# A change to a kernel

A Trainium2 kernel in raw Bass. Each change is traced through the code before it is run; then its result is given, and at the end why.

## The inputs

The reference program's inputs, by name, type and shape:

~~~text
x: float32 [6250, 96]
src: int32 [106250]
dst: int32 [106250]
edge_attr_17: float32 [106250, 17]
edge_attr_96: float32 [106250, 96]
L0_gnn_W1: float32 [96, 17]
L0_gnn_b1: float32 [96]
L0_gnn_W2: float32 [96, 96]
L0_gnn_b2: float32 [96]
L0_gnn_Ws: float32 [96, 96]
L0_gnn_bs: float32 [96]
L0_gnn_Wn: float32 [96, 96]
L0_gnn_bn: float32 [96]
L1_gnn_W_self1: float32 [96, 96]
L1_gnn_W_neigh1: float32 [96, 96]
L1_gnn_b1: float32 [96]
L1_gnn_W_self2: float32 [96, 96]
L1_gnn_W_neigh2: float32 [96, 96]
L1_gnn_b2: float32 [96]
L2_gnn_Wq: float32 [96, 96]
L2_gnn_bq: float32 [96]
L2_gnn_Wk: float32 [96, 96]
L2_gnn_bk: float32 [96]
L2_gnn_We: float32 [96, 96]
L2_gnn_be: float32 [96]
L2_gnn_Wv: float32 [96, 96]
L2_gnn_bv: float32 [96]
L3_gnn_Wl1: float32 [96, 96]
L3_gnn_bl1: float32 [96]
L3_gnn_Wr1: float32 [96, 96]
L3_gnn_Wl2: float32 [96, 96]
L3_gnn_bl2: float32 [96]
L3_gnn_Wr2: float32 [96, 96]
~~~

## The kernel

This version passes the check below. Parts that the changes do not touch are left out, as marked.

~~~python
import concourse.bass as bass
from concourse import mybir
from contextlib import ExitStack
F32 = mybir.dt.float32
BF16 = mybir.dt.bfloat16
I32 = mybir.dt.int32
ALU = mybir.AluOpType
ACT = mybir.ActivationFunctionType
AX = mybir.AxisListType
P = 128
D = 96
ATTR = 17
HEADS = 8
HD = D // HEADS
N = 6250
E = 106250
TILES = -(-N // P)
NP = TILES * P
T = 4
GE = T * P
SLOTS = 4
BODIES = -(-E // (GE * SLOTS))
GROUPS = BODIES * SLOTS
EP = GROUPS * GE
WIN = 64
WIDE = 448
WIDES = NP // WIDE
TILE_LAG = 5
AHEAD = 2
HIGH = D + HEADS
EPS = 1e-5
BLOCK = 16
BLOCKS = P // BLOCK
BT = 3
CODES = BLOCK * TILES
RING = 4
CHUNKS = 4
PIECES = BLOCKS
PIECE_K = [TILES * g // PIECES for g in range(PIECES + 1)]
PARTS = 3
CREDIT = 4
GATED, SAGE, ATTEND = "gated", "sage", "attend"
ROUNDS = [(GATED, "first"), (SAGE, "hidden"), (SAGE, "project"), (ATTEND, "attended"),
          (SAGE, "hidden"), (SAGE, "output")]
LAYER_SRC = {"first": "x", "hidden": "x", "project": "h", "output": "h"}
NORMED = [r for r, (_, n) in enumerate(ROUNDS) if n != "hidden"]
BLENDED = [r for r, (_, n) in enumerate(ROUNDS) if n in ("hidden", "project", "output")]
SUMMED = [2, 5]
HIDDEN = [r for r, (_, n) in enumerate(ROUNDS) if n == "hidden"]
WEIGHTED = [r for r, (k, _) in enumerate(ROUNDS) if k != SAGE]
BUILD = 1
LOADING = [2, 4, 5]
BEFORE = {1: 0, 2: 1, 4: 3, 5: 4}
CODE_STEPS = 5
SERVED = {0: 1, 1: 2, 3: 4, 4: 5}
RUNS = {
    True: dict(edge=WEIGHTED, own=[0], kept=[0, 2, 3], stored=[5], turned=[0, 1, 2, 3, 4]),
    False: dict(edge=list(range(6)), own=[r for r, (_, n) in enumerate(ROUNDS) if n != "attended"],
                kept=[0, 1, 2, 3, 4], stored=[0, 1, 3, 4, 5], turned=[2]),
}
W_NAMES = ["gate2", "self0", "bias0", "neigh0", "selfs1", "neigh1", "selfs2", "neigh2", "edge",
           "key", "value", "query", "selfs4", "neigh4", "selfs5", "neigh5"]
W_COL = {n: i * (D + 1) for i, n in enumerate(W_NAMES)}
W_WIDTH = len(W_NAMES) * (D + 1) + 1
ROUND_W = {1: ("selfs1", "neigh1"), 2: ("selfs2", "neigh2"), 4: ("selfs4", "neigh4"), 5: ("selfs5", "neigh5")}
C_IDENT, C_IOTA, C_WIDE, C_LIMIT = 0, P, P + WIDE, P + WIDE + WIDES
C_EPS = C_LIMIT + BODIES
C_NODE = C_EPS + 1
C_SHIFT = C_NODE + 1
C_CUM = C_SHIFT + TILES * BLOCKS
C_TRI = C_CUM + BLOCKS + 1
C_WIDTH = C_TRI + TILES
def build(nc, x, src, dst, dst_next, pairs, codes, dst_row, base, attr17, attr96, gate1, weights, consts, out):
    with ExitStack() as ctx:
        def sb(name, shape, dt=F32):
            return ctx.enter_context(nc.sbuf_tensor(name, shape, dt))
        def sem(name):
            return ctx.enter_context(nc.semaphore(name))
        table = {r: nc.dram_tensor(f"table{r}", (NP, D), F32).ap() for r in (0, 1, 3, 4)}
        table_kv = nc.dram_tensor("table_kv", (NP, 2 * D), F32).ap()
        table_q = nc.dram_tensor("table_q", (NP, D), F32).ap()
        table_qp = nc.dram_tensor("table_qp", (NP, PARTS * D), BF16).ap()
        matrix = nc.dram_tensor("matrix", (NP, NP), BF16).ap()
        block_starts = nc.dram_tensor("block_starts", (TILES, BLOCKS), I32).ap()
# ... lines 85 to 137 left out
        before = sb("before", [TILES, BLOCKS + 1])
# ... lines 139 to 169 left out
        bank = [ctx.enter_context(nc.psum_tensor(f"bank{i}", [P, 512], F32)) for i in range(8)]
        PRODUCT = [bank[4], bank[5]]
        TURN, NODE = bank[6], bank[7]
# ... lines 173 to 195 left out
        node_made = sem("node_made"); node_kept = sem("node_kept"); table_stored = sem("table_stored")
# ... lines 197 to 203 left out
        chunk_summed = sem("chunk_summed"); folded = sem("folded"); acc_cleared = sem("acc_cleared")
        served_summed = sem("served_summed"); served_kept = sem("served_kept"); y_part_made = sem("y_part_made")
        kv_stored = sem("kv_stored"); q_stored = sem("q_stored")
        ident = con[:, C_IDENT:C_IDENT + P]
        def w(name, k=D + 1, n=D):
            return wts[0:k, W_COL[name]:W_COL[name] + n]
        plan = {}
        def group(r, b, q, of=None, back=0):
            k = (of or plan["edge"]).index(r)
            return b * SLOTS + (k * GROUPS + q + 1 + CREDIT - back)
        def tile(r, j, of=None, back=0):
            k = r if of is None else of.index(r)
            return j + (k * TILES + 1 + CREDIT - back)
        def body(r, b, of=None, back=0):
            k = (of or plan["edge"]).index(r)
            return b + (k * BODIES + 1 - back)
        def block_of(j, g):
            return j * BLOCKS + (g + 1 + CREDIT)
        def hot_of(j, g, i, back=0):
            return j * (BLOCKS * BT) + (g * BT + i + 1 + CREDIT - back)
        def chunk_of(r, j, c=CHUNKS - 1):
            return j * CHUNKS + (BLENDED.index(r) * TILES * CHUNKS + c + 1)
        def loads_of(r, p, half):
            return half * 16 + (LOADING.index(r) * ((TILES + 1 - p) // 2) + 1) * 16
        def y_step(r, j, n):
            return j * 4 + (list(SERVED).index(r) * TILES * 4 + CREDIT + 1 + n)
        def q_part(j, step):
            return j * 5 + (CREDIT + 1 + step)
        def window(r, b, q, v, back=0):
            return b * (SLOTS * WIDES) + v + ((r * GROUPS + q) * WIDES + 1 + CREDIT - back)
        def start(eng, *sems):
            for s in sems:
                eng.sem_inc(s, CREDIT)
        def passed(eng):
            eng.sem_inc(waits_passed[eng.engine], 1)
        def schedule(eng, r, near, groups, nodes):
            if near:
                with eng.Fori(0, TILE_LAG) as b:
                    groups(b, lambda place: None)
                with eng.Fori(TILE_LAG, BODIES) as b:
                    groups(b, lambda place: nodes(place, b - TILE_LAG, b))
                for j in range(BODIES - TILE_LAG, TILES):
                    for place in range(SLOTS + 1):
                        nodes(place, j, BODIES)
            else:
                with eng.Fori(0, BODIES) as b:
                    groups(b, lambda place: None)
                with eng.Fori(0, TILES - 1) as j:
                    for place in range(SLOTS + 1):
                        nodes(place, j, BODIES)
                for place in range(SLOTS + 1):
                    nodes(place, TILES - 1, BODIES)
        def dense(eng, r, step):
            lag = 1 if r == BUILD else 0
            def at(s, parity, half):
                def j(back):
                    if isinstance(s, int) and not 0 <= s - back < TILES:
                        return None
                    n = s - back if isinstance(s, int) else half * 2 + (parity - back)
                    return n, (parity - back) % 2, half + (parity - back) // 2
                step(j, lag)
            for s in range(4):
                at(s, s % 2, s // 2)
            with eng.Fori(2, TILES // 2) as half:
                for parity in range(2):
                    at(half * 2 + parity, parity, half)
            for s in range(TILES - TILES % 2, TILES + lag + 2):
                at(s, s % 2, s // 2)
        def window_starts(eng, b):
            _, starts = nc.values_load_multi_w_load_instructions(
                base_int[0:1, bass.ds(b * SLOTS, SLOTS)], engines=[eng.engine], min_val=0, max_val=NP - WIN)
            return starts
        def either(eng, program):
            eng.wait_ge(ready, 1)
            near = eng.value_load(near_flag[0:1, 0:1], min_val=0, max_val=1)
            with eng.If(near):
                plan.update(RUNS[True])
                program(True)
            with eng.Else():
                plan.update(RUNS[False])
                program(False)
        block = ctx.enter_context(nc.Block())
        @block.sync
        def _(sp):
# ... lines 288 to 299 left out
            def find_starts():
                sp.wait_ge(starts_made, 3)
                sp.dma_start(block_starts, starts_int[:, :]).then_inc(starts_stored, 16)
                sp.wait_ge(starts_stored, 16)
                sp.dma_start(starts_row[:, :], block_starts.rearrange("(o j) b -> o (j b)", o=1)).then_inc(starts_landed, 16)
                sp.wait_ge(starts_landed, 16)
            def build(j, lag):
                if j(0):
                    n, p, half = j(0)
                    if not isinstance(n, int) or n >= 2:
                        sp.wait_ge(code_step, n * CODE_STEPS + (CREDIT - CODE_STEPS))
                    for g in range(0, BLOCKS, 4):
                        _, four = nc.values_load_multi_w_load_instructions(
                            starts_row[0:1, slice(n * BLOCKS + g, n * BLOCKS + g + 4) if isinstance(n, int) else bass.ds(n * BLOCKS + g, 4)],
                            engines=[sp.engine], min_val=0, max_val=2 * EP)
                        for i in range(4):
# ... lines 316 to 319 left out
            def store(n, p, half):
                sp.wait_ge(block_kept, block_of(n, BLOCKS - 1))
                rows_at = slice(n * P, (n + 1) * P) if isinstance(n, int) else bass.ds(n * P, P)
                sp.dma_start(matrix[rows_at, :], strip[p][:, 0:NP]).then_inc(strip_stored[p], 16)
            def load(r):
                def step(j, lag):
                    if not j(0):
                        return
                    n, p, half = j(0)
                    rows_at = slice(n * P, (n + 1) * P) if isinstance(n, int) else bass.ds(n * P, P)
                    for c in range(CHUNKS):
                        if isinstance(n, int) and n < 2:
                            sp.wait_ge(*last_use[r])
                        else:
                            sp.wait_ge(chunk_summed, chunk_of(r, n, c) - 2 * CHUNKS)
                        cols = slice(PIECE_K[2 * c] * P, PIECE_K[2 * c + 2] * P)
                        sp.dma_start(strip[p][:, cols], matrix[rows_at, cols]).then_inc(chunk_landed[p][c], 16)
                return step
            def program(near):
                for r, (kind, _) in enumerate(ROUNDS):
                    if kind == SAGE:
                        if near and r == BUILD:
                            find_starts()
                            dense(sp, r, build)
                            for p in range(2):
                                sp.wait_ge(strip_stored[p], 16 * ((TILES + 1 - p) // 2))
                        elif near:
                            dense(sp, r, load(r))
                        continue
                    if kind == ATTEND:
                        sp.wait_ge(q_stored, 16 * TILES + 16)
                    with sp.Fori(0, BODIES) as b:
                        starts = window_starts(sp, b) if kind == ATTEND and near else None
                        for q in per:
                            if kind == GATED:
                                sp.wait_ge(hidden_summed, group(r, b, q, [0], SLOTS))
                                sp.dma_start(attr_n[q][:, :], attr17[:, bass.ds((b * SLOTS + q) * GE, GE)]).then_inc(attr_landed[q], 16)
                            else:
                                sp.wait_ge(weights_summed, group(r, b, q, WEIGHTED, SLOTS))
                                sp.dma_start(attr_w[q][0:D, :], attr96[:, bass.ds((b * SLOTS + q) * GE, GE)]).then_inc(attr_landed[q], 16)
                                if near:
                                    sp.wait_ge(onehot_t_made, group(r, b, q, [r], SLOTS))
                                    sp.dma_start(dst_wide[q][:, :], dst_row[:, bass.ds((b * SLOTS + q) * GE, GE)].partition_broadcast(WIN)).then_inc(dst_wide_landed[q], 16)
                                    sp.wait_ge(query_summed, group(r, b, q, [r], SLOTS))
                                    sp.dma_start(q_win[q][:, :], table_qp[bass.ds(starts[q], WIN), :]).then_inc(q_win_landed[q], 16)
                sp.wait_ge(table_stored, 16 * TILES * len(plan["stored"]) + 16)
            either(sp, program)
        @block.gpsimd
        def _(pool):
            def program(near):
                for r in plan["edge"]:
                    kind = ROUNDS[r][0]
                    if kind == ATTEND and near:
                        pool.wait_ge(chunk_summed, chunk_of(r - 1, TILES - 1))
                        nc.gpsimd.memset(acc[:, :], 0.0).then_inc(acc_cleared, 1)
                    if kind == ATTEND:
                        pool.wait_ge(kv_stored, 16 * TILES + 16)
                        pool.wait_ge(q_stored, 16 * TILES + 16)
                    elif r:
                        pool.wait_ge(table_stored, 16 * TILES * (plan["stored"].index(r - 1) + 1) + 16)
                    width = 2 * D if kind == ATTEND else D
                    with pool.Fori(0, BODIES) as b:
                        for q in per:
                            pool.wait_ge(idx_staged, group(r, b, q))
                            passed(pool)
                            for t in range(T):
                                pool.indirect_dma_start(
                                    out=rows[q][:, t * width:(t + 1) * width], out_offset=None, in_=gathered_from[r],
                                    in_offset=bass.IndirectOffsetOnAxis(ap=staged[q][:, t:t + 1], axis=0),
                                ).then_inc(rows_landed[q], 16)
                            if kind == ATTEND and not near:
                                pool.wait_ge(products_made, group(r, b, q, [r], 1))
                                passed(pool)
                                for t in range(T):
                                    pool.indirect_dma_start(
                                        out=q_rows[:, t * D:(t + 1) * D], out_offset=None, in_=table_q,
                                        in_offset=bass.IndirectOffsetOnAxis(ap=staged_dst[q][:, t:t + 1], axis=0),
                                    ).then_inc(q_rows_landed, 16)
            either(pool, program)
        @block.scalar
        def _(act):
            start(act, idx_staged, exp_made, acc_staged, acc_zeroed, x_staged,
                  x_turn_made, root_made, node_kept, new_turn_made, kvq_made, block_kept, served_kept)
            for s in (table_stored, kv_stored, q_stored):
                act.sem_inc(s, 16)
            def at(j, size):
                return slice(j * size, (j + 1) * size) if isinstance(j, int) else bass.ds(j * size, size)
            def deviation(r, j):
                if r in NORMED:
                    act.wait_ge(moments_made, tile(r, j, NORMED))
                    act.wait_ge(node_made, tile(r, j, back=1))
                    nc.scalar.activation(root[:, :], moments[:, 1:2], ACT.Sqrt, bias=con[:, C_EPS:C_EPS + 1]).then_inc(root_made, 1)
            def keep(r, j, near):
                what = ROUNDS[r][1]
                act.wait_ge(node_made, tile(r, j))
                if r in plan["kept"]:
                    passed(act)
                    kept = hs_all if what == "hidden" else xs_all
                    nc.scalar.copy(kept[:, at(j, D)], new_tile[:, :]).then_inc(node_kept, 1)
                if r in plan["stored"]:
                    k = N - j * P if isinstance(j, int) and what == "output" and j == TILES - 1 else P
                    act.dma_start(stored_to[r][slice(j * P, j * P + k) if isinstance(j, int) else bass.ds(j * P, k), :],
                                  new_tile[0:k, :]).then_inc(table_stored, 16)
            def turn(r, j):
                act.wait_ge(new_turned, tile(r, j, plan["turned"]))
                nc.scalar.copy(new_turn[0:D, :], TURN[0:D, 0:P]).then_inc(new_turn_made, 1)
            def serve(r, j, near):
                if r in SERVED:
                    act.wait_ge(served_summed, tile(r, j, list(SERVED)))
                    act.wait_ge(y_part_made, y_step(r, j, -1))
                    passed(act)
                    nc.scalar.copy(own_all[:, at(j, D)], NODE[:, 0:D])
                    nc.scalar.copy(y_tile[:, :], NODE[:, D:2 * D]).then_inc(served_kept, 1)
                    return
                act.wait_ge(kvq_summed, tile(r, j, [r]))
                act.wait_ge(kv_stored, 16 * j + 16)
                act.wait_ge(q_stored, 16 * j + 16)
                nc.scalar.copy(kvq_tile[:, 0:2 * D], NODE[:, 0:2 * D])
                nc.scalar.mul(kvq_tile[:, 2 * D:3 * D], NODE[:, 2 * D:3 * D], float(HD) ** -0.5).then_inc(kvq_made, 1)
                act.wait_ge(kvq_made, tile(r, j, [r]))
                act.dma_start(table_kv[at(j, P), :], kvq_tile[:, 0:2 * D]).then_inc(kv_stored, 16)
                if not near:
                    act.dma_start(table_q[at(j, P), :], kvq_tile[:, 2 * D:3 * D]).then_inc(q_stored, 16)
            def store_q(j):
                act.wait_ge(q_part_made, q_part(j, 4))
                act.dma_start(table_qp[at(j, P), :], q_parts[:, :, :].rearrange("p k d -> p (k d)")).then_inc(q_stored, 16)
            def strips(r):
                def step(j, lag):
                    for g in range(BLOCKS):
                        done, ready_tile = j(lag + 1), j(lag + 2)
                        if g == 1 and ready_tile and r in plan["turned"]:
                            turn(r, ready_tile[0])
                        if g == 3 and done:
                            deviation(r, done[0])
                        if g == 4 and ready_tile and r in plan["turned"]:
                            serve(r, ready_tile[0], True)
                        if g == 6 and done:
                            keep(r, done[0], True)
                        if r == BUILD and j(0):
                            n, p, half = j(0)
                            if g == 0:
                                if not isinstance(n, int) or n >= 2:
                                    act.wait_ge(chunk_summed, chunk_of(r, n) - 2 * CHUNKS)
                                    act.wait_ge(strip_stored[p], half * 16)
                            act.wait_ge(hot_summed, hot_of(n, g, BT - 1))
                            to = strip[p].rearrange("p (k d) -> p k d", d=P)
                            for h in range(2):
                                ins = nc.scalar.copy(to[:, :, g * BLOCK + h * BLOCK // 2:g * BLOCK + (h + 1) * BLOCK // 2],
                                                     bank[2 * (g % 2) + h][:, 0:CODES // 2].rearrange("p (d k) -> p k d", k=TILES))
                            ins.then_inc(block_kept, 1)
                    if r == 2 and j(lag + 2):
                        store_q(j(lag + 2)[0])
                return step
            def groups(r, near):
                kind = ROUNDS[r][0]
                def run(b, node):
                    for q in per:
                        node(q)
                        n = q + AHEAD
                        act.wait_ge(group_summed, group(r, b, n, back=SLOTS))
                        passed(act)
                        cols = bass.ds((b * SLOTS + n) * T, T)
                        if not near:
                            nc.scalar.copy(staged_dst[n % SLOTS][:, :], dst_idx[:, cols])
                        nc.scalar.copy(staged[n % SLOTS][:, :], src_idx[:, cols]).then_inc(idx_staged, 1)
                        if kind == ATTEND:
                            act.wait_ge(capped_made, group(r, b, q, [r]))
                            act.wait_ge(group_summed, group(r, b, q, back=SLOTS))
                            nc.scalar.activation(msg[q][:, :, D:HIGH], capped[q % 2][:, :, :], ACT.Exp).then_inc(exp_made, 1)
                    node(SLOTS)
                return run
            def nodes(r, near):
                what = ROUNDS[r][1]
                operand = hs_all if LAYER_SRC.get(what) == "h" else xs_all
                def run(place, j, b):
                    cols = slice(j * P, (j + 1) * P) if isinstance(j, int) else bass.ds(j * P, P)
                    feats = slice(j * D, (j + 1) * D) if isinstance(j, int) else bass.ds(j * D, D)
                    if place == 0:
                        act.wait_ge(group_added, group(r, b, 0, back=1))
                        act.wait_ge(node_made, tile(r, j, back=1))
                        passed(act)
                        nc.scalar.copy(acc_tile[:, :], acc[:, cols]).then_inc(acc_staged, 1)
                        if r in plan["own"]:
                            nc.scalar.copy(x_tile[:, :], operand[:, feats]).then_inc(x_staged, 1)
                    if place == 1 and not near:
                        act.wait_ge(acc_staged, tile(r, j, plan["edge"]))
                        passed(act)
                        nc.scalar.copy(acc[:, cols], zeros[0:HIGH, :]).then_inc(acc_zeroed, 1)
                    if place == 1 and r in plan["own"]:
                        act.wait_ge(x_turned, tile(r, j, plan["own"]))
                        nc.scalar.copy(x_turn[0:D, :], TURN[0:D, 0:P]).then_inc(x_turn_made, 1)
                    if place == 3:
                        deviation(r, j)
                    if place == SLOTS:
                        keep(r, j, near)
                        if r in plan["turned"]:
                            turn(r, j)
                            serve(r, j, near)
                return run
            def program(near):
                for q in range(AHEAD):
                    if not near:
                        nc.scalar.copy(staged_dst[q][:, :], dst_idx[:, q * T:(q + 1) * T])
                    nc.scalar.copy(staged[q][:, :], src_idx[:, q * T:(q + 1) * T]).then_inc(idx_staged, 1)
                act.wait_ge(x_landed, 16)
                for r in range(len(ROUNDS)):
                    if r in plan["edge"]:
                        schedule(act, r, near, groups(r, near), nodes(r, near))
                    else:
                        dense(act, r, strips(r))
            either(act, program)
        @block.vector
        def _(dve):
            start(dve, hidden_made, onehot_t_made, q_part_made, onehot_made, msg_made, group_added, key_scaled, products_made, score_summed, score_low,
                  capped_made, wide_rel_made, wide_hot_made, wide_added, degree_made, averaged_made, blended, resid_made, stats_made,
                  moments_made, rstd_made, denom_made, inv_denom_made, attended, node_made,
                  code_step, hot_made, folded, y_part_made)
            nc.vector.memset(zeros[:, :], 0.0)
            nc.vector.memset(x_turn[D:D + 1, :], 1.0)
            nc.vector.memset(new_turn[D:D + 1, :], 1.0)
            for i in range(2):
                nc.vector.memset(hidden[i][D:D + 1, :], 1.0)
            for q in per:
                nc.vector.memset(attr_w[q][D:D + 1, :], 1.0)
                nc.vector.memset(msg[q][:, :, D:D + 1], 1.0)
            nc.vector.memset(worst[:, 6:7], 0.0).then_inc(cleared, 1)
            dve.wait_ge(cleared, 1)
            steps = [0]
            def then(ins):
                steps[0] += 1
                ins.then_inc(prep, 1)
                dve.wait_ge(prep, steps[0])
# ... lines 552 to 556 left out
            then(nc.vector.tensor_copy(dst_f[:, :], dst_idx[:, 0:GROUPS * T]))
            by_body = [P, BODIES, SLOTS * T]
            then(nc.vector.tensor_tensor(rel[:, :].rearrange("p (b t) -> p b t", t=SLOTS * T),
                                         dst_f[:, :].rearrange("p (b t) -> p b t", t=SLOTS * T),
                                         con[:, C_LIMIT:C_LIMIT + BODIES].unsqueeze(2).to_broadcast(by_body), ALU.subtract))
            then(nc.vector.tensor_reduce(worst[:, 0:1], rel[:, :], AX.X, ALU.min))
            then(nc.vector.tensor_tensor(rel[:, :].rearrange("p (g t) -> p g t", t=T),
# ... lines 564 to 583 left out
            iota = con[:, C_IOTA:C_IOTA + WIDE]
            def groups(r, near):
                kind = ROUNDS[r][0]
                high = {GATED: D + 1, SAGE: D, ATTEND: HIGH}[kind]
                def hot(b, q):
                    dve.wait_ge(group_summed, group(r, b, q, back=SLOTS))
                    nc.vector.tensor_tensor(
                        onehot[q][:, :, :], iota[:, 0:WIN].unsqueeze(1).to_broadcast([P, T, WIN]),
                        rel[:, bass.ds((b * SLOTS + q) * T, T)].unsqueeze(2).to_broadcast([P, T, WIN]),
                        ALU.is_equal).then_inc(onehot_made, 1)
                def hide(b, q):
                    dve.wait_ge(hidden_summed, group(r, b, q, [0]))
                    dve.wait_ge(weights_summed, group(r, b, q, WEIGHTED, 2))
                    nc.vector.tensor_scalar(hidden[q % 2][0:D, :], bank[q % 2][0:D, :], wts[0:D, W_WIDTH - 1:W_WIDTH],
                                            0.0, ALU.add, ALU.max).then_inc(hidden_made, 1)
                def hot_t(b, q):
                    dve.wait_ge(dst_wide_landed[q], body(r, b, [r]) * 16)
                    dve.wait_ge(query_summed, group(r, b, q, [r], 2))
                    nc.vector.tensor_scalar(onehot_t[q % 2][:, :], dst_wide[q][:, :], win_node[:, bass.ds(b * SLOTS + q, 1)],
                                            None, ALU.is_equal).then_inc(onehot_t_made, 1)
                def gate(b, q):
                    dve.wait_ge(weights_summed, group(r, b, q, WEIGHTED))
                    dve.wait_ge(rows_landed[q], body(r, b) * (16 * T))
                    dve.wait_ge(group_summed, group(r, b, q, back=SLOTS))
                    nc.vector.tensor_tensor(msg[q][:, :, 0:D], bank[2 + q % 2][:, 0:T * D].rearrange("p (t d) -> p t d", d=D),
                                            rows[q][:, 0:T * D].rearrange("p (t d) -> p t d", d=D),
                                            ALU.mult).then_inc(msg_made, 1)
# ... lines 611 to 638 left out
                def add(b, q, starts):
                    dve.wait_ge(group_summed, group(r, b, q))
                    dve.wait_ge(group_added, group(r, b, q, back=1))
                    at = acc[0:high, bass.ds(starts[q], WIN)]
                    nc.vector.tensor_tensor(at, at, bank[4 + q % 2][0:high, 0:WIN], ALU.add).then_inc(group_added, 1)
                def add_wide(b, q):
                    with dve.Fori(0, WIDES) as v:
                        dve.wait_ge(wide_summed, window(r, b, q, v, 1))
                        nc.vector.tensor_scalar(wide_rel[:, :], dst_f[:, bass.ds((b * SLOTS + q) * T, T)],
# ... lines 648 to 657 left out
                    dve.sem_inc(group_added, 1)
                def run(b, node):
                    starts = window_starts(dve, b) if near else None
                    def ahead(q):
                        if near and kind == ATTEND:
                            hot_t(b, q)
                        if kind == GATED:
                            hide(b, q)
                        if near:
                            hot(b, q)
                    ahead(0)
                    for q in per:
                        if q + 1 < SLOTS:
                            ahead(q + 1)
                        if kind == GATED:
                            gate(b, q)
                        if kind == ATTEND:
                            attend_scores(b, q)
                        if kind == ATTEND and near and q:
                            attend_values(b, q - 1)
                        behind = 2 if kind == ATTEND else 1
                        if near and q >= behind:
                            add(b, q - behind, starts)
                        if not near:
                            if kind == ATTEND:
                                attend_values(b, q)
                            add_wide(b, q)
                        node(q)
                    if near:
                        if kind == ATTEND:
                            attend_values(b, SLOTS - 1)
                            add(b, SLOTS - 2, starts)
                        add(b, SLOTS - 1, starts)
                    node(SLOTS)
                return run
            def nodes(r, near):
                what = ROUNDS[r][1]
                def sums(j, parity=None):
                    one = slice(j, j + 1) if isinstance(j, int) else bass.ds(j, 1)
                    feats = slice(j * D, (j + 1) * D) if isinstance(j, int) else bass.ds(j * D, D)
                    if r in plan["edge"]:
                        dve.wait_ge(node_summed, tile(r, j, plan["edge"]))
# ... lines 700 to 756 left out
                def finish(j):
                    if r in NORMED:
                        dve.wait_ge(root_made, tile(r, j, NORMED))
                        nc.vector.reciprocal(rstd[:, :], root[:, :]).then_inc(rstd_made, 1)
                        dve.wait_ge(rstd_made, tile(r, j, NORMED))
                    stored_now = stored_before(plan["stored"], r, j)
                    dve.wait_ge(table_stored, stored_now)
                    dve.wait_ge(node_kept, kept_before(plan["kept"], r, j))
                    if r in plan["turned"]:
                        dve.wait_ge(new_turned, tile(r, j, plan["turned"], 1))
                    elif near:
                        dve.wait_ge(new_turned, TILES * len(plan["turned"]) + CREDIT)
                    if what == "hidden":
                        nc.vector.tensor_scalar(new_tile[:, :], blend[:, :], 0.0, None, ALU.max).then_inc(node_made, 1)
                    else:
                        nc.vector.tensor_scalar(new_tile[:, :], resid[:, :], moments[:, 0:1], rstd[:, 0:1],
                                                ALU.subtract, ALU.mult).then_inc(node_made, 1)
                def split_q(j):
                    def step(ins, n):
                        ins.then_inc(q_part_made, 1)
                        dve.wait_ge(q_part_made, q_part(j, n))
# ... lines 778 to 784 left out
                    step(nc.vector.tensor_copy(q_parts[:, 2, :], q_rest[:, 1, :]), 4)
                def split_y(j):
                    def step(ins, n):
                        ins.then_inc(y_part_made, 1)
                        dve.wait_ge(y_part_made, y_step(r, j, n))
                    y = y_of[SERVED[r]]
                    part = [y[:, slice((j * PARTS + k) * D, (j * PARTS + k + 1) * D) if isinstance(j, int)
                              else bass.ds(j * (PARTS * D) + k * D, D)] for k in range(PARTS)]
                    dve.wait_ge(served_kept, tile(r, j, list(SERVED)))
                    step(nc.vector.tensor_copy(part[0], y_tile[:, :]), 0)
                    step(nc.vector.tensor_tensor(y_rest[:, :], y_tile[:, :], part[0], ALU.subtract), 1)
                    step(nc.vector.tensor_copy(part[1], y_rest[:, :]), 2)
                    step(nc.vector.tensor_tensor(part[2], y_rest[:, :], part[1], ALU.subtract), 3)
                def served(j):
                    if what == "project":
                        split_q(j)
                    elif r in SERVED:
                        split_y(j)
                def run(place, j, b):
                    if place == 2:
                        sums(j)
                    if place == 3:
                        finish(j)
                    if place == SLOTS and near:
                        served(j)
                run.sums, run.finish, run.served = sums, finish, served
                return run
            def find_starts():
                def then_start(ins, n):
                    ins.then_inc(starts_made, 1)
                    dve.wait_ge(starts_made, n)
                dve.wait_ge(degrees_turned, 1)
                nc.vector.tensor_copy(before[:, :], TURN[0:TILES, 0:BLOCKS + 1]).then_inc(starts_made, 1)
                dve.wait_ge(degrees_turned, 2)
                nc.vector.tensor_copy(tiles_before[:, :], TURN[0:TILES, 0:1]).then_inc(starts_made, 1)
                dve.wait_ge(starts_made, 2)
                nc.vector.tensor_scalar(starts_int[:, :], before[:, 0:BLOCKS], tiles_before[:, 0:1], 2.0, ALU.add,
                                        ALU.mult).then_inc(starts_made, 1)
            def code_edges(n, p, half):
                count = [0]
                def step(ins):
                    count[0] += 1
                    ins.then_inc(code_step, 1)
                    dve.wait_ge(code_step, n * CODE_STEPS + (CREDIT + count[0]))
                edges = pair[p][:, :].rearrange("p (e c) -> p e c", c=2)
                shift = slice(C_SHIFT + n * BLOCKS, C_SHIFT + (n + 1) * BLOCKS) if isinstance(n, int) else bass.ds(n * BLOCKS + C_SHIFT, BLOCKS)
                dve.wait_ge(pair_landed[p], half * (16 * BLOCKS) + 16 * BLOCKS)
                step(nc.vector.tensor_scalar(high_int[:, :], edges[:, :, 0], 7, None, ALU.arith_shift_right))
# ... lines 833 to 839 left out
            def strips(r):
                node = nodes(r, True)
                def step(j, lag):
                    if r == BUILD and j(0):
                        code_edges(*j(0))
                    for g in range(BLOCKS):
                        done, ready_tile = j(lag + 1), j(lag + 2)
                        if g == 0 and done:
                            node.sums(done[0], done[1])
                        if g == 4 and done:
                            node.finish(done[0])
                        if g == 6 and ready_tile:
                            node.served(ready_tile[0])
                        if r == BUILD and j(0):
                            n, p, half = j(0)
                            for i in range(BT):
                                slot, e = (g * BT + i) % RING, g * BT + i
                                dve.wait_ge(hot_summed, hot_of(n, g, i, RING))
                                nc.vector.tensor_scalar(low_hot[slot], con[:, C_IOTA:C_IOTA + P], low[p][:, e:e + 1], None, ALU.is_equal)
                                nc.vector.tensor_scalar(code_hot[slot], code_iota[:, :], code[p][:, e:e + 1], None,
                                                        ALU.is_equal).then_inc(hot_made, 1)
                return step
            def program(near):
                for r in range(len(ROUNDS)):
                    if near and r == BUILD:
                        find_starts()
                    if r not in plan["edge"]:
                        dense(dve, r, strips(r))
                        continue
                    if near:
                        if r:
                            dve.wait_ge(acc_cleared, 1)
                    elif r:
                        dve.wait_ge(acc_zeroed, TILES * r + CREDIT)
                    schedule(dve, r, near, groups(r, near), nodes(r, near))
            either(dve, program)
        @block.tensor
        def _(pe):
            start(pe, hidden_summed, weights_summed, group_summed, query_summed, wide_summed,
                  x_turned, node_summed, new_turned, kvq_summed, hot_summed, served_summed)
            pe.wait_ge(prep, 22)
            nc.tensor.transpose(TURN[0:1, 0:P], worst[:, 6:7], ident).then_inc(worst_turned, 1)
            def groups(r, near):
                kind = ROUNDS[r][0]
                high = {GATED: D + 1, SAGE: D, ATTEND: HIGH}[kind]
                def edge_hidden(b, q):
                    pe.wait_ge(attr_landed[q], body(r, b, WEIGHTED) * 16)
                    pe.wait_ge(hidden_made, group(r, b, q, [0], 2))
                    nc.tensor.matmul(bank[q % 2][0:D, :], w_gate1[:, :], attr_n[q][:, :], start=True,
                                     stop=True).then_inc(hidden_summed, 1)
                def edge_weights(b, q):
                    if kind == GATED:
                        pe.wait_ge(hidden_made, group(r, b, q, [0]))
                        pe.wait_ge(msg_made, group(r, b, q, WEIGHTED, 2))
                        lhs, rhs, to = hidden[q % 2], w("gate2"), bank[2 + q % 2]
                    else:
                        pe.wait_ge(attr_landed[q], body(r, b, WEIGHTED) * 16)
                        pe.wait_ge(key_scaled, group(r, b, q, [r], 2))
                        lhs, rhs, to = attr_w[q], w("edge"), bank[q % 2]
                    for t in range(T):
                        mm = nc.tensor.matmul(to[:, t * D:(t + 1) * D], lhs[:, t * P:(t + 1) * P], rhs, start=True, stop=True)
                    mm.then_inc(weights_summed, 1)
# ... lines 902 to 910 left out
                def summed(q, t):
                    return rows[q][:, t * D:(t + 1) * D] if kind == SAGE else msg[q][:, t, 0:high]
                def have_messages(b, q):
                    if kind == SAGE:
                        pe.wait_ge(rows_landed[q], body(r, b) * (16 * T))
                    else:
                        pe.wait_ge(msg_made, group(r, b, q, WEIGHTED))
# ... lines 918 to 925 left out
                def sum_wide(b, q):
                    have_messages(b, q)
                    passed(pe)
                    with pe.Fori(0, WIDES) as v:
                        pe.wait_ge(wide_hot_made, window(r, b, q, v))
                        pe.wait_ge(wide_added, window(r, b, q, v, 1))
# ... lines 932 to 937 left out
                def ahead(b, q):
                    if kind == GATED:
                        edge_hidden(b, q)
                    if kind == ATTEND:
                        edge_weights(b, q)
                        if near:
                            edge_queries(b, q)
                def run(b, node):
                    ahead(b, 0)
                    for q in per:
                        node(q)
                        if q + 1 < SLOTS:
                            ahead(b, q + 1)
                        if kind == GATED:
                            edge_weights(b, q)
                        if near and kind != SAGE and q:
                            sum_group(b, q - 1)
                        if near and kind == SAGE:
                            sum_group(b, q)
                        if not near:
                            sum_wide(b, q)
                    if near and kind != SAGE:
                        sum_group(b, SLOTS - 1)
                    node(SLOTS)
                return run
            def nodes(r, near):
                what = ROUNDS[r][1]
                def run(place, j, b):
                    if place == 1 and r in plan["own"]:
                        pe.wait_ge(x_staged, tile(r, j, plan["own"]))
                        nc.tensor.transpose(TURN[0:D, 0:P], x_tile[:, :], ident).then_inc(x_turned, 1)
                    if place == 2:
                        pe.wait_ge(acc_staged, tile(r, j, plan["edge"]))
                        pe.wait_ge(node_made, tile(r, j, back=1))
                        if what == "attended":
                            nc.tensor.transpose(NODE[:, 0:HIGH], acc_tile[:, :], ident[0:HIGH, 0:HIGH]).then_inc(node_summed, 1)
                            return
                        pe.wait_ge(x_turn_made, tile(r, j, plan["own"]))
                        if what == "first":
                            nc.tensor.matmul(NODE[:, 0:D + 1], x_turn[:, :], w("self0", n=D + 1), start=True, stop=False)
                            nc.tensor.matmul(NODE[:, 0:D + 1], acc_tile[0:D + 1, :], w("neigh0", n=D + 1), start=False,
                                             stop=True).then_inc(node_summed, 1)
                        else:
                            if what == "project":
                                pe.wait_ge(kvq_made, tile(r, j, [r], 1))
                            own, neigh = ROUND_W[r]
                            nc.tensor.matmul(NODE[:, 0:D], x_turn[:, :], w(own), start=True, stop=True)
                            nc.tensor.matmul(NODE[:, D:2 * D], acc_tile[0:D, :], w(neigh, k=D), start=True,
                                             stop=True).then_inc(node_summed, 1)
                    if place == SLOTS and r in plan["turned"]:
                        turn(r, j)
                        serve(r, j)
                return run
            def turn(r, j):
                pe.wait_ge(node_made, tile(r, j))
                pe.wait_ge(new_turn_made, tile(r, j, plan["turned"], 1))
                nc.tensor.transpose(TURN[0:D, 0:P], new_tile[:, :], ident).then_inc(new_turned, 1)
            def serve(r, j):
                pe.wait_ge(new_turn_made, tile(r, j, plan["turned"]))
                if r in SERVED:
                    pe.wait_ge(served_kept, tile(r, j, list(SERVED), 1))
                    own, neigh = ROUND_W[SERVED[r]]
                    nc.tensor.matmul(NODE[:, 0:D], new_turn[:, :], w(own), start=True, stop=True)
                    nc.tensor.matmul(NODE[:, D:2 * D], new_turn[:, :], w(neigh), start=True, stop=True).then_inc(served_summed, 1)
                    return
                pe.wait_ge(kvq_made, tile(r, j, [r], 1))
                for i, name in enumerate(("key", "value", "query")):
                    mm = nc.tensor.matmul(NODE[:, i * D:(i + 1) * D], new_turn[:, :], w(name), start=True, stop=True)
                mm.then_inc(kvq_summed, 1)
            def find_starts():
                pe.wait_ge(degree_made, TILES + CREDIT)
                nc.tensor.matmul(TURN[0:TILES, 0:BLOCKS + 1], deg_all[:, :], con[:, C_CUM:C_CUM + BLOCKS + 1], start=True,
                                 stop=True).then_inc(degrees_turned, 1)
                pe.wait_ge(starts_made, 1)
                nc.tensor.matmul(TURN[0:TILES, 0:1], con[0:TILES, C_TRI:C_TRI + TILES], before[:, BLOCKS:BLOCKS + 1], start=True,
                                 stop=True).then_inc(degrees_turned, 1)
            def strips(r):
                def build_block(n, p, g):
                    pe.wait_ge(block_kept, block_of(n, g) - 2)
                    for i in range(BT):
                        slot = (g * BT + i) % RING
                        pe.wait_ge(hot_made, hot_of(n, g, i))
                        for h in range(2):
                            mm = nc.tensor.matmul(bank[2 * (g % 2) + h][:, 0:CODES // 2], low_hot[slot],
                                                  code_hot[slot][:, h * CODES // 2:(h + 1) * CODES // 2], start=(i == 0), stop=(i == BT - 1))
                        mm.then_inc(hot_summed, 1)
                def multiply(n, p, half, piece):
                    if piece == 0:
                        if isinstance(n, int) and n == 0:
                            pe.wait_ge(y_part_made, y_step(BEFORE[r], TILES - 1, 3))
                        pe.wait_ge(folded, tile(r, n, BLENDED, 2))
                        if r == BUILD:
                            pe.wait_ge(block_kept, block_of(n, BLOCKS - 1))
                    if r != BUILD and piece % 2 == 0:
                        pe.wait_ge(chunk_landed[p][piece // 2], loads_of(r, p, half))
                    for k in range(PIECE_K[piece], PIECE_K[piece + 1]):
                        mm = nc.tensor.matmul(PRODUCT[p][:, 0:PARTS * D], strip[p][:, k * P:(k + 1) * P],
                                              y_of[r][:, k * PARTS * D:(k + 1) * PARTS * D], start=(k == 0), stop=(k == TILES - 1))
                    if piece % 2:
                        mm.then_inc(chunk_summed, 1)
                def step(j, lag):
                    ready_tile = j(lag + 2) if r in plan["turned"] else None
                    for g in range(PIECES):
                        if r == BUILD and j(0):
                            build_block(j(0)[0], j(0)[1], g)
                        if g == 0 and ready_tile:
                            turn(r, ready_tile[0])
                        if g == 3 and ready_tile:
                            serve(r, ready_tile[0])
                        if j(lag):
                            multiply(*j(lag), g)
                return step
            def program(near):
                for r in range(len(ROUNDS)):
                    if near and r == BUILD:
                        find_starts()
                    if r in plan["edge"]:
                        schedule(pe, r, near, groups(r, near), nodes(r, near))
                    else:
                        dense(pe, r, strips(r))
            either(pe, program)
def before_tile(of, r, j):
    whole = len([k for k in of if k < r]) * TILES
    return j + whole if r in of else whole
def stored_before(of, r, j):
    n = before_tile(of, r, j)
    return n * 16 + 16
def kept_before(of, r, j):
    return before_tile(of, r, j) + CREDIT
def kernel(**inputs):
    import numpy as np
    import concourse.bacc as _bacc
    from concourse.bass_utils import run_bass_kernel_spmd as _run
    v = {k: np.asarray(a) for k, a in inputs.items()}
    f = np.float32
    def by_tile(a, fill):
        a = np.concatenate([a, np.full(EP - E, fill, a.dtype)])
        a = a.reshape(GROUPS * T, P).T
        return np.ascontiguousarray(np.concatenate([a, a[:, :AHEAD * T]], axis=1))
    dst = np.concatenate([v["dst"], np.full(EP - E, NP - 1, v["dst"].dtype)])
    packed = np.zeros((D + 1, W_WIDTH), f)
    def put(name, matrix, bias=None):
        packed[0:D, W_COL[name]:W_COL[name] + D] = matrix
        if bias is not None:
            packed[D, W_COL[name]:W_COL[name] + D] = bias
    put("gate2", v["L0_gnn_W2"].T, v["L0_gnn_b2"])
# ... lines 1084 to 1103 left out
    con[:, C_WIDE:C_WIDE + WIDES] = np.arange(WIDES, dtype=f) * WIDE
    con[:, C_LIMIT:C_LIMIT + BODIES] = (np.arange(BODIES, dtype=f) - (TILE_LAG - 1)) * P
    con[:, C_EPS] = EPS
    con[:, C_NODE] = np.arange(P, dtype=f)
# ... lines 1108 to 1115 left out
    arrays = {
# ... lines 1117 to 1121 left out
        "codes": np.tile(np.arange(CODES, dtype=np.float16), (P, 1)),
# ... lines 1123 to 1131 left out
    args = {n: nc.dram_tensor(f"in_{n}", a.shape, mybir.dt.from_np(a.dtype), kind="ExternalInput").ap()
            for n, a in arrays.items()}
    out = nc.dram_tensor("out_x", (N, D), F32, kind="ExternalOutput").ap()
# ... lines 1135 to 1138 left out
~~~

## The check

Each version is built for the chip and then run in the instruction-level simulator with its race detector on. The run must end, and the outputs must be finite and agree with the reference within bounds. A version can fail by a data race, a semaphore race, a deadlock, NaN or inf, wrong values, a read of memory that it has not written, or a refusal by the build. The simulator fills memory that was never written with NaN and refuses most reads of bytes that still belong to an earlier tile.

## Change 1, to the kernel above

~~~diff
--- before.py
+++ after.py
@@ -236,23 +236,36 @@
                 eng.sem_inc(s, CREDIT)
         def passed(eng):
             eng.sem_inc(waits_passed[eng.engine], 1)
-        def schedule(eng, r, near, groups, nodes):
+        def schedule(eng, r, near, groups, nodes, served):
             if near:
+                def places(j, b):
+                    def run(place):
+                        if not isinstance(j, int) or j:
+                            served(place, j - 1)
+                        nodes(place, j, b)
+                    return run
                 with eng.Fori(0, TILE_LAG) as b:
                     groups(b, lambda place: None)
-                with eng.Fori(TILE_LAG, BODIES) as b:
+                with eng.Fori(TILE_LAG, TILE_LAG + 1) as b:
                     groups(b, lambda place: nodes(place, b - TILE_LAG, b))
+                with eng.Fori(TILE_LAG + 1, BODIES) as b:
+                    groups(b, places(b - TILE_LAG, b))
                 for j in range(BODIES - TILE_LAG, TILES):
                     for place in range(SLOTS + 1):
+                        places(j, BODIES)(place)
+                for place in range(SLOTS + 1):
+                    served(place, TILES - 1)
+            else:
+                def whole(j):
+                    for place in range(SLOTS + 1):
                         nodes(place, j, BODIES)
-            else:
+                    for place in range(SLOTS + 1):
+                        served(place, j)
                 with eng.Fori(0, BODIES) as b:
                     groups(b, lambda place: None)
                 with eng.Fori(0, TILES - 1) as j:
-                    for place in range(SLOTS + 1):
-                        nodes(place, j, BODIES)
-                for place in range(SLOTS + 1):
-                    nodes(place, TILES - 1, BODIES)
+                    whole(j)
+                whole(TILES - 1)
         def dense(eng, r, step):
             lag = 1 if r == BUILD else 0
             def at(s, parity, half):
@@ -443,6 +456,13 @@
             def store_q(j):
                 act.wait_ge(q_part_made, q_part(j, 4))
                 act.dma_start(table_qp[at(j, P), :], q_parts[:, :, :].rearrange("p k d -> p (k d)")).then_inc(q_stored, 16)
+            def served(r, near):
+                def run(place, j):
+                    if r in plan["turned"] and place == 0:
+                        turn(r, j)
+                    if r in plan["turned"] and place == 1:
+                        serve(r, j, near)
+                return run
             def strips(r):
                 def step(j, lag):
                     for g in range(BLOCKS):
@@ -512,9 +532,6 @@
                         deviation(r, j)
                     if place == SLOTS:
                         keep(r, j, near)
-                        if r in plan["turned"]:
-                            turn(r, j)
-                            serve(r, j, near)
                 return run
             def program(near):
                 for q in range(AHEAD):
@@ -524,7 +541,7 @@
                 act.wait_ge(x_landed, 16)
                 for r in range(len(ROUNDS)):
                     if r in plan["edge"]:
-                        schedule(act, r, near, groups(r, near), nodes(r, near))
+                        schedule(act, r, near, groups(r, near), nodes(r, near), served(r, near))
                     else:
                         dense(act, r, strips(r))
             either(act, program)
@@ -805,8 +822,6 @@
                         sums(j)
                     if place == 3:
                         finish(j)
-                    if place == SLOTS and near:
-                        served(j)
                 run.sums, run.finish, run.served = sums, finish, served
                 return run
             def find_starts():
@@ -871,7 +886,9 @@
                             dve.wait_ge(acc_cleared, 1)
                     elif r:
                         dve.wait_ge(acc_zeroed, TILES * r + CREDIT)
-                    schedule(dve, r, near, groups(r, near), nodes(r, near))
+                    node = nodes(r, near)
+                    schedule(dve, r, near, groups(r, near), node,
+                             lambda place, j: node.served(j) if near and place == 3 else None)
             either(dve, program)
         @block.tensor
         def _(pe):
@@ -984,8 +1001,12 @@
                             nc.tensor.matmul(NODE[:, 0:D], x_turn[:, :], w(own), start=True, stop=True)
                             nc.tensor.matmul(NODE[:, D:2 * D], acc_tile[0:D, :], w(neigh, k=D), start=True,
                                              stop=True).then_inc(node_summed, 1)
-                    if place == SLOTS and r in plan["turned"]:
+                return run
+            def served(r, near):
+                def run(place, j):
+                    if r in plan["turned"] and place == 0:
                         turn(r, j)
+                    if r in plan["turned"] and place == 1:
                         serve(r, j)
                 return run
             def turn(r, j):
@@ -1052,7 +1073,7 @@
                     if near and r == BUILD:
                         find_starts()
                     if r in plan["edge"]:
-                        schedule(pe, r, near, groups(r, near), nodes(r, near))
+                        schedule(pe, r, near, groups(r, near), nodes(r, near), served(r, near))
                     else:
                         dense(pe, r, strips(r))
             either(pe, program)
~~~

### Trace

1. The diff, hunk by hunk.
- `schedule` gains `served`. The near form peels one trip, `Fori(TILE_LAG, TILE_LAG + 1)`, then interleaves `served(place, j - 1)` before `nodes(place, j, b)`, and drains with `served(place, TILES - 1)`. The far form runs all places of `nodes`, then all of `served`.
- Scalar gains `served`: `turn` at place 0 and `serve` at place 1. Near, its copies touch TURN, NODE, `new_turn`, `own_all`, `y_tile`, `new_turn_made` and `served_kept`.
- Scalar `nodes` loses `turn`/`serve` at place SLOTS, and its `schedule` call gains an argument.
- Vector loses `served(j)` at place SLOTS and gets `node.served(j)` at place 3, near only. It touches `y_tile`, `y_rest`, the y parts and `y_part_made`.
- Tensor `nodes` loses `turn`/`serve` at SLOTS. The new `served` has them at places 0 and 1, touching TURN, NODE, `new_turned` and, near, `served_summed`. The call is updated.

2. Trip counts. P = 128 gives TILES = 49. E / 2048 gives BODIES = 52. Near: bodies 0..4 have no node work, body 5 does tile 0, and bodies 6..51 do tiles 1..46 with `served` 0..45. The Python tail does j = 47 with served 46 and j = 48 with served 47, then served 48. Every tile is served once, and no index falls below 0. Far: 0..47 in the loop, then 48. The counts agree with `tile(r, j, ...)`.

3. Which rounds use this? Near `edge` is WEIGHTED = [0, 3], and both are in `turned` and in SERVED {0:1, 1:2, 3:4, 4:5}. `own` near is [0] only, so round 3 has no x transpose and no x_turn copy.

4. Can round 0 block, say at j = 10 with served 9? Tensor place 0 is turn(9), waiting `node_made` 9, made at Vector place 3 of the previous body. Scalar place 0 copies TURN to `new_turn`, then stages acc and x for 10. Tensor place 1 is serve(9), which waits `new_turn_made` 9 and `served_kept` 8, then the x transpose waits `x_staged` 10. Scalar place 1 waits `served_summed` 9 and `y_step(r, 9, -1)`, which is all four steps of tile 8, done at Vector place 3 of tile 9. Vector place 3 does split_y(9) after `served_kept` 9, then finish(10) after `root_made` 10 and `new_turned` 9. Scalar's deviation at place 3 needs `moments_made` 10 from place 2. No cycle appears in these printed waits.

5. TURN in round 0. Is turn(9) ordered after Scalar's read of the x transpose of tile 9? Tensor place 2 of tile 9 had `pe.wait_ge(x_turn_made, tile(r, j, plan["own"]))`, so yes. Is the x transpose of 10 after Scalar's read of turn(9)? serve(9), just in front of it on the queue, waits `new_turn_made` 9. Ordered.

6. `new_tile` in both rounds: finish(j) overwrites it after `dve.wait_ge(new_turned, tile(r, j, plan["turned"], 1))`, which is turn(j-1). That transpose now runs at place 0 of j, before place 3. Keep(j-1) is covered by `node_kept`, or by `table_stored` where the round stores. Safe.

7. NODE in round 0. serve(9) writes NODE[:, 0:192], and Scalar reads it into `own_all` and `y_tile` at place 1 of tile 10. Tensor writes NODE again at place 2 of tile 10. What stands between? `acc_staged` 10 no longer helps, because Scalar now issues it at place 0, ahead of the copies. But `x_turn_made` 10 is incremented by the x_turn copy, which follows both NODE copies in Scalar's strict FIFO, and Tensor waits for it at place 2. Round 0 is ordered by that line.

8. NODE in round 3: does anything replace `x_turn_made`? The Tensor lines at place 2 are
`pe.wait_ge(acc_staged, tile(r, j, plan["edge"]))`,
`pe.wait_ge(node_made, tile(r, j, back=1))`,
then `nc.tensor.transpose(NODE[:, 0:HIGH], acc_tile[:, :], ident[0:HIGH, 0:HIGH])` and `return`. The branch `what == "attended"` leaves before the `x_turn_made` wait. Before the change, `acc_staged` for j came after serve(j-1) on Scalar's queue, so it implied that the copies were done. That implication is gone.

9. The tail by hand, j = 47, where no group code lies between places, so no unseen body matters.
- Scalar, place 0: turn(46), then acc copy 47, incrementing `acc_staged` to 1*49 + 47 + 1 + 4 = 101.
- Scalar, place 1: waits `served_summed` for tile 46, then `nc.scalar.copy(own_all[...], NODE[:, 0:D])` and `nc.scalar.copy(y_tile[:, :], NODE[:, D:2 * D]).then_inc(served_kept, 1)`.
- Tensor, place 0: turn(46). Place 1: serve(46), two matmuls into NODE, `served_summed` incremented. Place 2: needs `acc_staged` >= 101, which may already be true, since Scalar's acc copy needs nothing from serve(46). It also needs `node_made` for tile 46, already waited in turn(46). The transpose into NODE[:, 0:104] goes at once.
So once the serve matmul ends, Scalar's reads of columns 0..191 and Tensor's write of columns 0..103 are both free. Tensor's next wait on `served_kept` 46 is in serve(47), one tile later.

10. Could another wait carry the order indirectly? The copies' completion is published by `served_kept` or by later Scalar increments. `served_kept` is waited by Vector at place 3 and by Tensor's next serve, both after the transpose. `node_made` at this value is tile 46's, from Vector before the serve. In the tail `acc_staged` 47 precedes the copies. Nothing closes it. The Trainium skill's PSUM page says a Tensor write and a Scalar read in one bank and quadrant at once are an unarbitrated collision with wrong data, and disjoint columns do not save it.

11. Middle bodies of round 3, briefly. Between Tensor places 1 and 2 lie `ahead(b, 2)` and `sum_group(b, 0)`. The printed waits are `attr_landed[2]`, `key_scaled` two groups back and `msg_made` for group 0, whose exp Scalar issues before its node(1). `edge_queries` and `sum_group` are partly left out, so the middle is not relied on. The tail suffices.

12. A second reader: Vector `sums(47)` reads NODE after `node_summed` 47, which has no order with Scalar's copies either. Its NODE reads are among the left-out lines, so this is secondary.

13. Far form: all of serve(j-1) precedes Scalar's place 0 of j, so `acc_staged` again covers the copies. DVE serves nothing there, as before.

14. Round changes: round 1's `find_starts` overwrites TURN after Tensor's serve(48) waited `new_turn_made`. Fine.

15. Weighing: rounds 0 to 2 offer no earlier fault in the printed lines. In round 3 the transpose into NODE has lost its order against Scalar's served copies, structurally and on every schedule. Wrong numbers would be a consequence, but the race detector should meet the unordered accesses first. The forecast is a data race on NODE.

Verdict before the run: it fails with a data race (chance of passing: 4 in 100).

### Result

The version failed with a data race.

~~~text
PsumBankConflict: PSUM bank conflict (core 0): PE WRITE(bank7) and the earlier Activation READ(bank7) both use PSUM bank 7, partitions 0-31, and nothing orders them: the earlier instruction is Activation instruction #1933 and engine PE is only synchronized with Activation instructions through #1931.
Prior Instruction I-3123 : ACT TensorCopy out=[dt.float32@y_tile_set:[[96, 128], [1, 96]]] in=[dt.float32@bank7_set+96:[[512, 128], [1, 96]]]  update:S[served_kept]++1
Current Instruction I-11274 :  PE Matmult wait:S[node_made]>=R[PE_tmp_11198] out=[dt.float32@bank7_set:[[512, 128], [1, 104]]] in=[dt.float32@con_set:[[1094, 104], [1, 104]], dt.float32@acc_tile_set:[[128, 104], [1, 128]]] start_tensor_calc=True stop_tensor_calc=True is_transpose=True tile_size=(128, 128) tile_position=(0, 0)  update:S[node_summed]++1
~~~

## Trying a fix

Step 8 found it: the PE WRITE is round 3's `NODE[:, 0:HIGH]` transpose, the Activation READ is `y_tile`'s copy, #1933, past #1931. `node_made` waits on a register, so a loop body failed. A near-only `served_kept` wait is needed; far round 3 never increments it.

~~~diff
--- before.py
+++ after.py
@@ -988,4 +988,6 @@
                         pe.wait_ge(node_made, tile(r, j, back=1))
                         if what == "attended":
+                            if near:
+                                pe.wait_ge(served_kept, tile(r, j, list(SERVED), 1))
                             nc.tensor.transpose(NODE[:, 0:HIGH], acc_tile[:, :], ident[0:HIGH, 0:HIGH]).then_inc(node_summed, 1)
                             return
~~~

At tile j the wait asks for 2*49 + j + 4, reached once tile j-1's `y_tile` copy is done; `own_all`'s copy precedes it, and Vector's NODE reads follow through `node_summed`. Scalar's copies need only Tensor's place 1 and Vector's previous split, so no cycle appears. Round 0 keeps `x_turn_made`. The remaining risk is a fault in left-out lines or later rounds, which the run had not reached; it looks small. Chance of passing: 89 in 100.

The patched version passed the check.

The run confirms that the near-only `served_kept` wait orders round 3's transpose. It cures the fault and keeps the interleaving; the version was not run on a chip. The wait also holds the Tensor work queued behind the transpose until the copies are done. "Scalar's copies need only Tensor's place 1 and Vector's previous split" is too narrow: `act.wait_ge(capped_made, group(r, b, q, [r]))` also stands ahead. "Vector's NODE reads" rests on left-out lines. By the printed waits, raising `acc_staged` behind the served copies would also order the transpose; that was not run.

## Why change 1 failed

The deciding rule comes from the Trainium skill's PSUM page: a Tensor write and a Scalar read must not meet in one bank and quadrant, disjoint columns included. Overlap on a chip raises an error and can corrupt the read (not run). Before the change, Scalar's served copies stood ahead of the next tile's `acc_staged` increment on its queue, so Tensor's wait for that increment covered them.

The trace in hindsight. Steps 8 and 9 decided it, and both hold. Recounted: 52 bodies, 49 tiles, and `acc_staged` 49 + 47 + 5 = 101 agree with the code. The trace proved the race in the unrolled tail. The message reports a loop instance, which settles the doubt that step 11 left open because `edge_queries` and `sum_group` are partly left out. Step 12's second reader, Vector in `sums`, rests on left-out lines. If it reads `NODE` after `node_summed`, the patched version orders it too, since the transpose now follows `served_kept`.

To carry over. When work is moved behind a semaphore increment on its engine's queue, list every wait on that semaphore that also covered the moved reads or writes. Check each round's branch separately, since an early `return` can skip the wait that protects the others.
